# A change to a kernel

A Trainium2 kernel in raw Bass. Each change is traced through the code before it is run; then its result is given, and at the end why.

## The inputs

From the reference program:

~~~python
kernel_name = 'mk_gnn_preln_d1_gnn_r32_fc3a4d'
_drawn_inputs = setup_inputs
def setup_inputs(seed: int=0):
    np.random.seed(seed)
    _w = jnp.asarray
    def _rec_inputs():
        import jax
        import jax.numpy as jnp
        _gk = jax.random.key(seed)
        x = -0.0003713 + 1 * jax.random.normal(jax.random.fold_in(_gk, 1), (50000, 256), jnp.float32)
        src = jax.random.randint(jax.random.fold_in(_gk, 2), (25000,), 0, 50000, jnp.int32)
        dst = jax.random.randint(jax.random.fold_in(_gk, 3), (25000,), 0, 50000, jnp.int32)
        _o = jnp.argsort(dst, stable=True)
        src = src[_o]
        dst = dst[_o]
        edge_attr_64 = 0.000189758 + 1.00013 * jax.random.normal(jax.random.fold_in(_gk, 11), (25000, 64), jnp.float32)
        return (x, src, dst, edge_attr_64)
    x, src, dst, edge_attr_64 = _rec_inputs()
    def _L0_gnn_setup():
        import jax, jax.numpy as jnp
        import numpy as np
        N_NODES = 50000
        N_EDGES = 25000
        NODE_DIM = 256
        EDGE_DIM = 64
        HIDDEN = 512
        OUT_DIM = 256
        key = jax.random.key(seed)
        ks = jax.random.split(key, 6)
        node_features = jax.random.normal(ks[0], (N_NODES, NODE_DIM), dtype=jnp.float32)
        edge_index = jax.random.randint(ks[1], (2, N_EDGES), 0, N_NODES, dtype=jnp.int64)
        edge_features = jax.random.normal(ks[2], (N_EDGES, EDGE_DIM), dtype=jnp.float32)
        in_dim = EDGE_DIM + NODE_DIM
        W1 = jax.random.normal(ks[3], (in_dim, HIDDEN), dtype=jnp.float32) * (1.0 / np.sqrt(in_dim))
        b1 = jnp.zeros((HIDDEN,), dtype=jnp.float32)
        W2 = jax.random.normal(ks[4], (HIDDEN, OUT_DIM), dtype=jnp.float32) * (1.0 / np.sqrt(HIDDEN))
        b2 = jnp.zeros((OUT_DIM,), dtype=jnp.float32)
        return {'node_features': node_features, 'edge_index': edge_index, 'edge_features': edge_features, 'W1': W1, 'b1': b1, 'W2': W2, 'b2': b2}
    _L0_gnn_all = _L0_gnn_setup()
    _L0_gnn_in = {k: v for k, v in _L0_gnn_all.items() if k in ('W1', 'b1', 'W2', 'b2')}
    del _L0_gnn_all
    return {'x': x, 'src': src, 'dst': dst, 'edge_attr_64': edge_attr_64, 'L0_gnn_W1': _L0_gnn_in['W1'], 'L0_gnn_b1': _L0_gnn_in['b1'], 'L0_gnn_W2': _L0_gnn_in['W2'], 'L0_gnn_b2': _L0_gnn_in['b2']}
def setup_inputs(seed=0):
    import zlib
    import numpy as np
    out = dict(_drawn_inputs(seed))
    spreads = {'L0_gnn_b1': (0.0, 0.1), 'L0_gnn_b2': (0.0, 0.1)}
    factors = {}
    for name, (base, spread) in spreads.items():
        noise = np.random.default_rng([zlib.crc32(name.encode()), seed]).standard_normal(out[name].shape)
        drawn = base * np.exp(spread * noise) if base else spread * noise
        out[name] = jnp.asarray(drawn.astype(out[name].dtype))
    for name, factor in factors.items():
        out[name] = (out[name] * factor).astype(out[name].dtype)
    return out
~~~

## The kernel

This version passes the check below. Parts that the changes do not touch are left out, as marked.

~~~python
from contextlib import ExitStack
import concourse.bass as bass
from concourse import mybir
ALU = mybir.AluOpType
ACT = mybir.ActivationFunctionType
AX_X = mybir.AxisListType.X
F32 = mybir.dt.float32
F32R = mybir.dt.float32r
BF16 = mybir.dt.bfloat16
I32 = mybir.dt.int32
U32 = mybir.dt.uint32
P = 128
SUB = 4
TILE = SUB * P
EPS = 1e-5
def past(eng, sem, value):
    if not isinstance(value, int) or value > 0:
        eng.wait_ge(sem, value)
def build(nc, x, src, dst, edge_attr, w1, b1, w2, b2, out):
    N, D = x.shape
    E, DE = edge_attr.shape
    H = w1.shape[1]
    CD, CH = D // P, H // P
    assert w1.shape[0] == DE + D and w2.shape == (H, D) and 2 * DE == P and CD == 2 and CH == 4
    TILES = -(-N // TILE)
    LAST = N - TILE
    NEW = (TILES - 1) * TILE - LAST
    assert TILES % 2 == 0 and N % TILE
    EP, GR = 125, 10
    ER_ = E // EP
    GP = ER_ // GR
    assert EP * GP * GR == E
    KS = SUB + 1
    CAP = E - P
    SLOTS = E // EP
    NQ = 16
    BLOCKS = N // (EP * NQ)
    assert BLOCKS * EP * NQ == N
    with ExitStack() as ctx:
        def sb(name, shape, dt=F32):
            return ctx.enter_context(nc.sbuf_tensor(name, shape, dt))
        def ps(name, shape, dt=F32):
            return ctx.enter_context(nc.psum_tensor(name, shape, dt))
        def sem(name):
            return ctx.enter_context(nc.semaphore(name))
        ident = sb("ident", [P, P])
        iota_row = sb("iota_row", [P, P])
        part_id = sb("part_id", [P, 1])
        base = sb("base", [P, TILES, SUB])
# ... lines 50 to 53 left out
        b2_row = sb("b2_row", [P, D])
# ... lines 55 to 58 left out
        w1_hi = sb("w1_hi", [P, CD, H], F32R)
        w1_lo = sb("w1_lo", [P, CD, H], F32R)
        wa_hi = sb("wa_hi", [P, H], F32R)
        wb_lo = sb("wb_lo", [P, H], F32R)
# ... lines 63 to 78 left out
        flag_i = sb("flag_i", [1, 1], I32)
        X = [sb(f"X{b}", [P, SUB, D]) for b in range(2)]
        XB = [sb(f"XB{b}", [P, SUB, D]) for b in range(2)]
        O = [sb(f"O{b}", [P, SUB, D]) for b in range(2)]
        HN = [sb(f"HN{b}", [P, SUB, D]) for b in range(2)]
        stats = [sb(f"stats{b}", [P, SUB, 6]) for b in range(2)]
        mv = [sb(f"mv{b}", [P, SUB, 2]) for b in range(2)]
# ... lines 86 to 89 left out
        ER = [sb(f"ER{b}", [P, SUB, DE]) for b in range(2)]
        DW = [sb(f"DW{b}", [P, SUB], I32) for b in range(2)]
        rel = [sb(f"rel{b}", [P, SUB]) for b in range(2)]
        ES = [sb(f"ES{b}", [P, SUB, 2 * DE + 2], F32R) for b in range(2)]
        OH = [sb(f"OH{b}", [P, SUB, P], F32R) for b in range(2)]
        cnt = sb("cnt", [P, SUB])
        rcp = sb("rcp", [P, SUB])
        SS = sb("SS", [P, SUB, 2 * DE + 2])
        sums = sb("sums", [P, SUB, DE])
        AG = sb("AG", [P, SUB, DE])
        HT_hi = sb("HT_hi", [P, CD, TILE], F32R)
        HT_lo = sb("HT_lo", [P, CD, TILE], F32R)
        QA = sb("QA", [P, TILE], F32R)
        QB = sb("QB", [P, TILE], F32R)
        H1_hi = sb("H1_hi", [P, CH, TILE], F32R)
        H1_lo = sb("H1_lo", [P, CH, TILE], F32R)
        g_dst = sb("g_dst", [EP, 1], I32)
        g_dstf = sb("g_dstf", [EP, 1])
        g_row = sb("g_row", [EP, EP])
        g_same = sb("g_same", [EP, EP])
# ... lines 110 to 113 left out
        g_edges = sb("g_edges", [EP, DE + 1])
# ... lines 115 to 121 left out
        g_sums_dram = nc.dram_tensor("g_sums_dram", (N + EP, DE + 1), F32).ap()
        g_means_dram = nc.dram_tensor("g_means_dram", (N, DE), F32).ap()
        g_ids_dram = nc.dram_tensor("g_ids_dram", (N, 1), I32).ap()
        PH = [ps(f"PH{c}", [P, TILE]) for c in range(CD)]
        PA = ps("PA", [P, TILE])
        PS = ps("PS", [P, 2, 256])
        P1 = [ps(f"P1{i}", [P, TILE]) for i in range(2)]
        P2 = [ps(f"P2{i}", [P, 2 * D]) for i in range(2)]
        s_const = sem("s_const")
        s_w = [sem(f"s_w{i}") for i in range(4)]
        s_zero = sem("s_zero")
        s_dst = sem("s_dst")
        s_whi = sem("s_whi")
        s_wlo = sem("s_wlo")
# ... lines 136 to 139 left out
        s_start = sem("s_start")
        s_x = [sem(f"s_x{b}") for b in range(2)]
        s_win = [sem(f"s_win{b}") for b in range(2)]
        s_xb = sem("s_xb")
        s_stats = sem("s_stats")
        s_mv = sem("s_mv")
        s_pool = sem("s_pool")
        s_norm = sem("s_norm")
        s_ln = sem("s_ln")
        s_rel = sem("s_rel")
# ... lines 150 to 153 left out
        s_sc = sem("s_sc")
        s_cnt = sem("s_cnt")
        s_rcp = sem("s_rcp")
        s_hl = sem("s_hl")
        s_agg = sem("s_agg")
        s_th = sem("s_th")
        s_ta = sem("s_ta")
        s_hhi = sem("s_hhi")
        s_hlo = sem("s_hlo")
        s_qhi = sem("s_qhi")
        s_qlo = sem("s_qlo")
        s_l1 = sem("s_l1")
        s_1hi = sem("s_1hi")
        s_1lo = sem("s_1lo")
        s_l2 = sem("s_l2")
        s_half = sem("s_half")
        s_fin = sem("s_fin")
        s_out = [sem(f"s_out{b}") for b in range(2)]
# ... lines 172 to 177 left out
        s_gv = sem("s_gv")
        s_gp = sem("s_gp")
# ... lines 180 to 194 left out
            def load_x(t, b):
                past(sp, s_ln, SUB * (t - 1))
                past(sp, s_xb, t - 1)
                past(sp, s_elo, t - 1)
                past(sp, s_rel, t - 1)
                first = LAST if isinstance(t, int) and t == TILES - 1 else t * TILE
                rows = x[first:first + TILE, :] if isinstance(t, int) else x[bass.ds(first, TILE), :]
                sp.dma_start(X[b][:], rows.rearrange("(j p) d -> p j d", p=P)).then_inc(s_x[b], 16)
# ... lines 203 to 217 left out
            def store(t, b):
                sp.wait_ge(s_fin, SUB * t + SUB)
                if isinstance(t, int) and t == TILES - 1:
                    j, p = NEW // P, NEW % P
                    rows = out[N - TILE + NEW:N - TILE + (j + 1) * P, :]
                    sp.dma_start(rows, O[b][p:P, j, :]).then_inc(s_out[b], 16)
                    sp.dma_start(out[N - TILE + (j + 1) * P:N, :].rearrange("(j p) d -> p j d", p=P),
                                 O[b][:, j + 1:SUB, :]).then_inc(s_out[b], 16)
                else:
                    rows = out[t * TILE:(t + 1) * TILE, :] if isinstance(t, int) else out[bass.ds(t * TILE, TILE), :]
                    sp.dma_start(rows.rearrange("(j p) d -> p j d", p=P), O[b][:]).then_inc(s_out[b], 16)
# ... lines 229 to 257 left out
        def _(pool):
# ... lines 259 to 287 left out
            def norm(t, b):
                pool.wait_ge(s_mv, SUB * t + SUB)
                past(pool, s_ln, SUB * (t - 1))
                pool.tensor_tensor(veps[b][:], mv[b][:, :, 1], eps[:], ALU.add).then_inc(s_pool, 1)
                pool.tensor_scalar(negm[b][:], mv[b][:, :, 0], -1.0, None, ALU.mult).then_inc(s_pool, 1)
                pool.wait_ge(s_pool, 3 * t + 2)
                pool.tensor_tensor(rstd[b][:], veps[b][:], half[:], ALU.pow).then_inc(s_pool, 1)
                pool.wait_ge(s_pool, 3 * t + 3)
                pool.tensor_tensor(shift[b][:], negm[b][:], rstd[b][:], ALU.mult).then_inc(s_norm, 1)
            def edges(t, b):
                pool.wait_ge(s_ehi, t + 1)
                pool.tensor_tensor(ES[b][:, :, DE:2 * DE], ER[b][:], ES[b][:, :, 0:DE],
                                   ALU.subtract).then_inc(s_elo, 1)
            def residual_in(t, b):
                past(pool, s_fin, SUB * (t - 1))
                pool.wait_ge(s_x[b], 16 * (t // 2 + 1) if isinstance(t, int) else 8 * t + (16 - 8 * b))
                pool.tensor_tensor(XB[b][:], X[b][:], b2_row[:].unsqueeze(1).to_broadcast([P, SUB, D]),
                                   ALU.add).then_inc(s_xb, 1)
            def means(t):
                pool.wait_ge(s_sc, 2 * t + 2)
                pool.tensor_tensor(sums[:], SS[:, :, 0:DE], SS[:, :, DE:2 * DE], ALU.add).then_inc(s_hl, 1)
                pool.wait_ge(s_hl, t + 1)
                pool.wait_ge(s_rcp, t + 1)
                past(pool, s_ta, t)
                pool.tensor_tensor(AG[:], sums[:], rcp[:].unsqueeze(2).to_broadcast([P, SUB, DE]),
                                   ALU.mult).then_inc(s_agg, 1)
            pool.wait_ge(s_w[3], 48)
            pool.wait_ge(s_start, 1)
            flag = pool.value_load(flag_i[0:1, 0:1], min_val=0, max_val=1 << 20)
            with pool.If(flag != 0):
# ... lines 318 to 328 left out
                for a, z in pieces:
                    pool.dma_start(rows[:, a:z], zero[:, 0:z - a]).then_inc(s_gclear, 16)
                pool.iota(g_ids[:], pattern=[[1, N // EP]], base=0, channel_multiplier=N // EP).then_inc(s_gnum, 1)
                pool.wait_ge(s_gnum, 1)
                pool.dma_start(g_ids_dram.rearrange("(p r) o -> p (r o)", p=EP), g_ids[:]).then_inc(s_gid, 16)
# ... lines 334 to 336 left out
                with pool.Fori(0, SLOTS) as i:
# ... lines 338 to 341 left out
                    pool.indirect_dma_start(g_old[:], None, g_sums_dram[:, :],
                                            bass.IndirectOffsetOnAxis(ap=g_dst[:].bitcast(U32), axis=0)).then_inc(s_gold, 16)
                    pool.wait_ge(s_gv, 9 * i + 9)
                    pool.sem_inc(s_gstep, 1)
                    pool.indirect_dma_start(g_sums_dram[:, :],
                                            bass.IndirectOffsetOnAxis(ap=g_idx[:].bitcast(U32), axis=0),
                                            g_new[:], None).then_inc(s_gput, 16)
                    pool.wait_ge(s_gput, 16 * i + 16)
                with pool.Fori(0, BLOCKS) as i:
# ... lines 351 to 353 left out
                    pool.dma_start(g_means_dram[bass.ds(i * (EP * NQ), EP * NQ), :]
                                   .rearrange("(p q) d -> p q d", p=EP), g_mean[:]).then_inc(s_gout, 16)
                    pool.wait_ge(s_gout, 16 * i + 16)
            norm(0, 0)
            edges(0, 0)
            residual_in(0, 0)
            means(0)
            norm(1, 1)
            edges(1, 1)
            residual_in(1, 1)
            for t in range(2):
                means(t + 1)
                norm(t + 2, t % 2)
# ... lines 367 to 374 left out
            means(TILES - 1)
        @block.scalar
        def _(act):
            act.dma_start(b2_row[:], b2.rearrange("(o d) -> o d", o=1).to_broadcast([P, D])).then_inc(s_w[3], 16)
            act.dma_start(w1_raw[:], w1[DE:DE + D, :].rearrange("(c p) h -> p c h", p=P)).then_inc(s_w[0], 16)
            for a in range(2):
                act.dma_start(wa_raw[a * DE:(a + 1) * DE, :], w1[0:DE, :]).then_inc(s_w[1], 16)
            act.wait_ge(s_zero, 3)
            for p in (64, 96):
                act.dma_start(b1_raw[p:p + 1, :], b1.rearrange("(o h) -> o h", o=1)).then_inc(s_w[2], 16)
            for a in range(2):
                act.dma_start(w2_raw[:, 2 * a:2 * a + 2, :],
                              w2[2 * a * P:2 * (a + 1) * P, :].rearrange("(c p) d -> p c d", p=P)).then_inc(s_w[3], 16)
            def layernorm(t, b):
                past(act, s_th, 2 * (t - 1))
                act.wait_ge(s_norm, t + 1)
                for j in range(SUB):
                    act.activation(HN[b][:, j, :], X[b][:, j, :], ACT.Relu, bias=shift[b][:, j:j + 1],
                                   scale=rstd[b][:, j:j + 1]).then_inc(s_ln, 1)
            def edges_high(t, b):
                act.wait_ge(s_win[b], 128 * (t // 2 + 1) if isinstance(t, int) else 64 * t + (128 - 64 * b))
                past(act, s_sum, 2 * (t - 1))
                act.activation(ES[b][:, :, 0:DE], ER[b][:], ACT.Copy).then_inc(s_ehi, 1)
            def transposed_high(t):
                past(act, s_l1, CH * t)
                for c in range(CD):
                    act.wait_ge(s_th, 2 * t + c + 1)
                    act.activation(HT_hi[:, c, :], PH[c][:], ACT.Copy).then_inc(s_hhi, 1)
                act.wait_ge(s_ta, t + 1)
                act.activation(QB[0:DE, :], PA[0:DE, :], ACT.Copy).then_inc(s_qhi, 1)
                act.wait_ge(s_qhi, 2 * t + 1)
                act.activation(QA[0:DE, :], QB[0:DE, :], ACT.Copy).then_inc(s_qhi, 1)
            def sums_out(t, q):
                act.wait_ge(s_sum, 2 * t + q + 1)
                past(act, s_agg, t)
                act.activation(SS[:, 2 * q:2 * q + 2, :], PS[:, :, 0:2 * DE + 2], ACT.Copy).then_inc(s_sc, 1)
            def hidden_high(t, later=True):
                for m in range(CH):
                    act.wait_ge(s_l1, CH * t + m + 1)
                    if m == 0:
                        past(act, s_l2, SUB * t)
                    act.activation(H1_hi[:, m, :], P1[m % 2][:], ACT.Relu).then_inc(s_1hi, 1)
                    if m < 2 and later:
                        sums_out(t + 1, m)
            act.wait_ge(s_w[0], 16)
            act.activation(w1_hi[:], w1_raw[:], ACT.Copy).then_inc(s_whi, 1)
            act.wait_ge(s_w[1], 32)
            act.activation(wa_hi[:], wa_raw[:], ACT.Copy).then_inc(s_whi, 1)
            act.wait_ge(s_w[2], 32)
            act.activation(b1_hi[DE:P, :], b1_raw[DE:P, :], ACT.Copy).then_inc(s_whi, 1)
            act.activation(wb_lo[64:96, :], b1_raw[64:96, :], ACT.Copy).then_inc(s_whi, 1)
            act.wait_ge(s_w[3], 48)
            act.activation(w2_both[:, :, 0, :], w2_raw[:], ACT.Copy).then_inc(s_whi, 1)
            layernorm(0, 0)
            edges_high(0, 0)
            sums_out(0, 0)
            sums_out(0, 1)
            transposed_high(0)
            layernorm(1, 1)
            edges_high(1, 1)
            for t in range(2):
                hidden_high(t)
                transposed_high(t + 1)
                layernorm(t + 2, t % 2)
                edges_high(t + 2, t % 2)
            with act.Fori(1, TILES // 2 - 1) as i:
                for h in range(2):
                    hidden_high(2 * i + h)
                    transposed_high(2 * i + (h + 1))
                    layernorm(2 * i + (h + 2), h)
                    edges_high(2 * i + (h + 2), h)
            hidden_high(TILES - 2)
            transposed_high(TILES - 1)
            hidden_high(TILES - 1, later=False)
        @block.vector
        def _(dve):
            dve.wait_ge(s_dst, 48)
            dve.tensor_copy(lasts[:], dst_a[:].rearrange("p (g r) -> p g r", r=GR)[:, :, GR - 1]).then_inc(s_srch, 1)
            dve.tensor_tensor(falls[:], dst_a[:], dst_b[:], ALU.is_gt).then_inc(s_srch, 1)
            dve.wait_ge(s_srch, 2)
            dve.tensor_reduce(fall[:], falls[:], AX_X, ALU.max).then_inc(s_fall, 1)
            dve.wait_ge(s_const, 1)
            for g in range(GP):
                dve.tensor_scalar(below[:, g, :], thresholds[:].rearrange("p k t -> p (k t)"), lasts[:, g:g + 1],
                                  None, ALU.is_gt).then_inc(s_below, 1)
            found = PS[:].rearrange("p a b -> p (a b)")
            dve.wait_ge(s_found, 1)
            dve.tensor_scalar(start_f[:], found[0:1, 0:KS * TILES], float(GR), float(CAP), ALU.mult,
                              ALU.min).then_inc(s_srch, 1)
# ... lines 464 to 466 left out
            dve.tensor_copy(start_i[:], start_f[:]).then_inc(s_srch, 1)
            dve.tensor_tensor(reach[:], end_f[:], start_f[:, 0:SUB * TILES], ALU.subtract).then_inc(s_srch, 1)
            dve.wait_ge(s_srch, 6)
            dve.tensor_reduce(longest[:], reach[:], AX_X, ALU.max).then_inc(s_srch, 1)
            dve.wait_ge(s_srch, 7)
            dve.tensor_scalar(misfit[:], longest[:], float(P - GR), None, ALU.is_gt).then_inc(s_srch, 1)
            dve.wait_ge(s_srch, 8)
            dve.tensor_tensor(flag_f[:], PA[0:1, 0:1], misfit[:], ALU.add).then_inc(s_srch, 1)
            dve.wait_ge(s_srch, 9)
            dve.tensor_copy(flag_i[:], flag_f[:]).then_inc(s_start, 1)
            dve.wait_ge(s_whi, 5)
            dve.tensor_tensor(w1_lo[:], w1_raw[:], w1_hi[:], ALU.subtract).then_inc(s_wlo, 1)
            dve.tensor_tensor(wb_lo[0:DE, :], wa_raw[0:DE, :], wa_hi[0:DE, :], ALU.subtract).then_inc(s_wlo, 1)
            dve.tensor_tensor(wb_lo[96:P, :], b1_raw[96:P, :], b1_hi[96:P, :], ALU.subtract).then_inc(s_wlo, 1)
            dve.tensor_tensor(w2_both[:, :, 1, :], w2_raw[:], w2_both[:, :, 0, :], ALU.subtract).then_inc(s_wlo, 1)
            dve.wait_ge(s_start, 1)
            flag = dve.value_load(flag_i[0:1, 0:1], min_val=0, max_val=1 << 20)
            with dve.If(flag != 0):
                dve.wait_ge(s_const, 9)
                dve.tensor_copy(start_i[:], thresholds[0:1].rearrange("p k t -> p (k t)")).then_inc(s_gst, 1)
                with dve.Fori(0, SLOTS) as i:
                    dve.wait_ge(s_gin, 32 * i + 32)
                    dve.tensor_copy(g_dstf[:], g_dst[:]).then_inc(s_gv, 1)
                    dve.wait_ge(s_gv, 9 * i + 1)
                    dve.tensor_scalar(g_row[:], iota_row[0:EP, 0:EP], 0.0, g_dstf[:], ALU.mult, ALU.add).then_inc(s_gv, 1)
                    dve.wait_ge(s_gp, 2 * i + 1)
                    dve.tensor_scalar(g_same[:], PA[0:EP, 0:EP], g_dstf[:], None, ALU.is_equal).then_inc(s_gv, 1)
                    dve.tensor_scalar(g_earlier[:], iota_row[0:EP, 0:EP], part_id[0:EP, :], None, ALU.is_lt).then_inc(s_gv, 1)
                    dve.wait_ge(s_gv, 9 * i + 4)
                    dve.tensor_tensor(g_earlier[:], g_earlier[:], g_same[:], ALU.mult).then_inc(s_gv, 1)
                    dve.wait_ge(s_gv, 9 * i + 5)
                    dve.tensor_reduce(g_count[:], g_earlier[:], AX_X, ALU.max).then_inc(s_gv, 1)
                    dve.scalar_tensor_tensor(out=g_move[:], in0=part_id[0:EP, :], scalar=float(N), in1=g_dstf[:],
                                             op0=ALU.add, op1=ALU.subtract).then_inc(s_gv, 1)
                    dve.wait_ge(s_gv, 9 * i + 7)
                    dve.scalar_tensor_tensor(out=g_idx[:], in0=g_move[:], scalar=g_count[:], in1=g_dstf[:],
                                             op0=ALU.mult, op1=ALU.add).then_inc(s_gv, 1)
                    dve.wait_ge(s_gold, 16 * i + 16)
                    dve.wait_ge(s_gp, 2 * i + 2)
                    dve.tensor_tensor(g_new[:], g_old[:], PS[0:EP, 0, 0:DE + 1], ALU.add).then_inc(s_gv, 1)
                with dve.Fori(0, BLOCKS) as i:
                    dve.wait_ge(s_gn, 16 * i + 16)
                    dve.tensor_scalar(g_cnt[:], g_blk[:, :, DE:DE + 1], 1.0, None, ALU.max).then_inc(s_gnv, 1)
                    dve.wait_ge(s_gnv, 3 * i + 1)
                    dve.reciprocal(g_rcp[:], g_cnt[:]).then_inc(s_gnv, 1)
                    dve.wait_ge(s_gnv, 3 * i + 2)
                    dve.tensor_tensor(g_mean[:], g_blk[:, :, 0:DE], g_rcp[:].to_broadcast([EP, NQ, DE]),
                                      ALU.mult).then_inc(s_gnv, 1)
            def stat(t, b, js):
                if js[0] == 0:
                    dve.wait_ge(s_x[b], 16 * (t // 2 + 1) if isinstance(t, int) else 8 * t + (16 - 8 * b))
                    past(dve, s_mv, SUB * (t - 1))
                for j in js:
                    dve.bn_stats(stats[b][:, j, :], X[b][:, j, :]).then_inc(s_stats, 1)
            def aggregate(t, b):
                past(dve, s_norm, t - 1)
                dve.wait_ge(s_stats, SUB * t + SUB)
                ends(t, b)
                for j in range(SUB):
                    dve.bn_aggr(mv[b][:, j, :], stats[b][:, j, :]).then_inc(s_mv, 1)
            def ends(t, b):
                dve.wait_ge(s_win[b], 128 * (t // 2 + 1) if isinstance(t, int) else 64 * t + (128 - 64 * b))
                first = base[:, t, :] if isinstance(t, int) else base[:, bass.ds(t, 1), :].rearrange("p o j -> p (o j)")
                dve.tensor_tensor(rel[b][:], DW[b][:], first, ALU.subtract).then_inc(s_rel, 1)
            def onehot(t, b):
                dve.wait_ge(s_rel, t + 1)
                past(dve, s_sum, 2 * (t - 1))
                for j in range(SUB):
                    dve.tensor_scalar(OH[b][:, j, :], iota_row[:], rel[b][:, j:j + 1], None,
                                      ALU.is_equal).then_inc(s_oh, 1)
            def counts(t):
                dve.wait_ge(s_sc, 2 * t + 2)
                past(dve, s_agg, t)
                dve.tensor_scalar(cnt[:], SS[:, :, 2 * DE], 1.0, None, ALU.max).then_inc(s_cnt, 1)
                dve.wait_ge(s_cnt, t + 1)
                dve.reciprocal(rcp[:], cnt[:]).then_inc(s_rcp, 1)
            def transposed_low(t):
                for c in range(CD):
                    dve.wait_ge(s_hhi, 2 * t + c + 1)
                    dve.tensor_tensor(HT_lo[:, c, :], PH[c][:], HT_hi[:, c, :], ALU.subtract).then_inc(s_hlo, 1)
                dve.wait_ge(s_qhi, 2 * t + 1)
                dve.tensor_tensor(QA[DE:P, :], PA[0:DE, :], QB[0:DE, :], ALU.subtract).then_inc(s_qlo, 1)
            def hidden_low(t, m):
                dve.wait_ge(s_1hi, CH * t + m + 1)
                dve.scalar_tensor_tensor(out=H1_lo[:, m, :], in0=P1[m % 2][:], scalar=0.0, in1=H1_hi[:, m, :],
                                         op0=ALU.max, op1=ALU.subtract).then_inc(s_1lo, 1)
            def residual(t, b, j):
                dve.wait_ge(s_l2, SUB * t + j + 1)
                if j == 0:
                    dve.wait_ge(s_xb, t + 1)
                    past(dve, s_out[b], 16 * (t // 2) if isinstance(t, int) else 8 * t - 8 * b)
                dve.tensor_tensor(XB[b][:, j, :], P2[j % 2][:, D:2 * D], XB[b][:, j, :], ALU.add).then_inc(s_half, 1)
                dve.wait_ge(s_half, SUB * t + j + 1)
                dve.tensor_tensor(O[b][:, j, :], P2[j % 2][:, 0:D], XB[b][:, j, :], ALU.add).then_inc(s_fin, 1)
            def prepare(t, b):
                stat(t, b, range(SUB))
                aggregate(t, b)
                onehot(t, b)
            def step(t, b, later=True, latest=True):
                hidden_low(t, 0)
                if latest:
                    stat(t + 2, b, (0, 1))
                hidden_low(t, 1)
                if latest:
                    stat(t + 2, b, (2, 3))
                if later:
                    counts(t + 1)
                hidden_low(t, 2)
                if latest:
                    aggregate(t + 2, b)
                hidden_low(t, 3)
                if later:
                    transposed_low(t + 1)
                if latest:
                    onehot(t + 2, b)
                for j in range(SUB):
                    residual(t, b, j)
            dve.wait_ge(s_const, 9)
            prepare(0, 0)
            counts(0)
            transposed_low(0)
            prepare(1, 1)
            step(0, 0)
            step(1, 1)
            with dve.Fori(1, TILES // 2 - 1) as i:
# ... lines 592 to 596 left out
        def _(pe):
            found = PS[:].rearrange("p a b -> p (a b)")
            pe.wait_ge(s_const, 3)
            for g in range(GP):
# ... lines 601 to 603 left out
                if g == 0:
                    pe.wait_ge(s_fall, 1)
                    pe.matmul(PA[0:1, 0:1], ones_f[0:EP, :], fall[:], start=True, stop=True)
            last.then_inc(s_found, 1)
            pe.wait_ge(s_const, 14)
            pe.wait_ge(s_start, 1)
            flag = pe.value_load(flag_i[0:1, 0:1], min_val=0, max_val=1 << 20)
            with pe.If(flag != 0):
                with pe.Fori(0, SLOTS) as i:
                    pe.wait_ge(s_gv, 9 * i + 2)
                    pe.transpose(PA[0:EP, 0:EP], g_row[:], ident[0:EP, 0:EP]).then_inc(s_gp, 1)
                    pe.wait_ge(s_gv, 9 * i + 3)
                    pe.matmul(PS[0:EP, 0, 0:DE + 1], g_same[:], g_edges[:], start=True, stop=True).then_inc(s_gp, 1)
            def edge_sums(t, b, q):
                if q == 0:
                    pe.wait_ge(s_oh, SUB * t + SUB)
                    pe.wait_ge(s_elo, t + 1)
                past(pe, s_sc, 2 * t + q)
                for j in range(2):
                    k = 2 * q + j
                    last = pe.matmul(PS[:, j, 0:2 * DE + 2], OH[b][:, k, :], ES[b][:, k, :], start=True, stop=True)
                last.then_inc(s_sum, 1)
            def transposes(t, b):
                pe.wait_ge(s_ln, SUB * t + SUB)
                past(pe, s_hlo, 2 * t)
                for c in range(CD):
                    for j in range(SUB):
                        if c == CD - 1 and j == SUB - 1:
                            pe.wait_ge(s_agg, t + 1)
                            past(pe, s_qhi, 2 * t)
                            past(pe, s_qlo, t)
                        last = pe.transpose(PH[c][:, j * P:(j + 1) * P], HN[b][:, j, c * P:(c + 1) * P], ident[:])
                    last.then_inc(s_th, 1)
                for j in range(SUB):
                    last = pe.transpose(PA[0:DE, j * P:(j + 1) * P], AG[:, j, :], ident[:])
                last.then_inc(s_ta, 1)
            def layer1(t, m):
                if m == 0:
                    pe.wait_ge(s_hlo, 2 * t + 2)
                    pe.wait_ge(s_qlo, t + 1)
                    pe.wait_ge(s_qhi, 2 * t + 2)
                past(pe, s_1lo, CH * t + m - 1)
                cols = slice(m * P, (m + 1) * P)
                terms = []
                for c in range(CD):
                    terms += [(w1_hi[:, c, cols], HT_hi[:, c, :]), (w1_hi[:, c, cols], HT_lo[:, c, :]),
                              (w1_lo[:, c, cols], HT_hi[:, c, :])]
                terms += [(wa_hi[:, cols], QA[:]), (wb_lo[:, cols], QB[:])]
                for n, (w, a) in enumerate(terms):
                    last = pe.matmul(P1[m % 2][:], w, a, start=(n == 0), stop=(n == len(terms) - 1))
                last.then_inc(s_l1, 1)
            def layer2(t):
                for j in range(SUB):
                    past(pe, s_fin, SUB * t + j - 1)
                    rows = slice(j * P, (j + 1) * P)
                    for m in range(CH):
                        if j == 0:
                            pe.wait_ge(s_1lo, CH * t + m + 1)
                        pe.matmul(P2[j % 2][:], H1_hi[:, m, rows], w2_both[:, m, :, :].rearrange("p a d -> p (a d)"),
                                  start=(m == 0), stop=False)
                        last = pe.matmul(P2[j % 2][:, 0:D], H1_lo[:, m, rows], w2_both[:, m, 0, :],
                                         start=False, stop=(m == CH - 1))
                    last.then_inc(s_l2, 1)
            def step(t, b, later=True):
                layer1(t, 0)
                if later:
                    edge_sums(t + 1, 1 - b, 0)
                layer1(t, 1)
                if later:
                    edge_sums(t + 1, 1 - b, 1)
                layer1(t, 2)
                layer1(t, 3)
                if later:
                    transposes(t + 1, 1 - b)
                layer2(t)
            edge_sums(0, 0, 0)
            edge_sums(0, 0, 1)
            transposes(0, 0)
            pe.wait_ge(s_wlo, 4)
            step(0, 0)
            step(1, 1)
            with pe.Fori(1, TILES // 2 - 1) as i:
# ... lines 686 to 689 left out
_INS = ["x", "src", "dst", "edge_attr_64", "L0_gnn_W1", "L0_gnn_b1", "L0_gnn_W2", "L0_gnn_b2"]
def kernel(**inputs):
# ... lines 692 to 697 left out
    for name in _INS:
        a = _np.ascontiguousarray(inputs[name])
        arrays[f"in_{name}_dram"] = a
        args.append(nc.dram_tensor(f"in_{name}_dram", a.shape, _mybir.dt.from_np(a.dtype), kind="ExternalInput").ap())
    shape = arrays["in_x_dram"].shape
    args.append(nc.dram_tensor("out_0_dram", shape, _mybir.dt.float32, kind="ExternalOutput").ap())
# ... lines 704 to 707 left out
~~~

## The check

Each version is built for the chip and then run in the instruction-level simulator with its race detector on. The run must end, and the outputs must be finite and agree with the reference within bounds. A version can fail by a data race, a semaphore race, a deadlock, NaN or inf, wrong values, a read of memory that it has not written, or a refusal by the build. The simulator fills memory that was never written with NaN and refuses most reads of bytes that still belong to an earlier tile.

## Change 1, to the kernel above

~~~diff
--- before.py
+++ after.py
@@ -127,8 +127,11 @@
         PS = ps("PS", [P, 2, 256])
         P1 = [ps(f"P1{i}", [P, TILE]) for i in range(2)]
         P2 = [ps(f"P2{i}", [P, 2 * D]) for i in range(2)]
+        def bank(t, m):
+            return (P1 + P2)[m] if isinstance(t, int) and t == 0 else P1[m % 2]
         s_const = sem("s_const")
         s_w = [sem(f"s_w{i}") for i in range(4)]
+        s_b2 = sem("s_b2")
         s_zero = sem("s_zero")
         s_dst = sem("s_dst")
         s_whi = sem("s_whi")
@@ -311,7 +314,11 @@
                 past(pool, s_ta, t)
                 pool.tensor_tensor(AG[:], sums[:], rcp[:].unsqueeze(2).to_broadcast([P, SUB, DE]),
                                    ALU.mult).then_inc(s_agg, 1)
-            pool.wait_ge(s_w[3], 48)
+            for t in range(2):
+                norm(t, t)
+                if t == 0:
+                    pool.wait_ge(s_b2, 16)
+                residual_in(t, t)
             pool.wait_ge(s_start, 1)
             flag = pool.value_load(flag_i[0:1, 0:1], min_val=0, max_val=1 << 20)
             with pool.If(flag != 0):
@@ -354,13 +361,9 @@
                     pool.dma_start(g_means_dram[bass.ds(i * (EP * NQ), EP * NQ), :]
                                    .rearrange("(p q) d -> p q d", p=EP), g_mean[:]).then_inc(s_gout, 16)
                     pool.wait_ge(s_gout, 16 * i + 16)
-            norm(0, 0)
             edges(0, 0)
-            residual_in(0, 0)
             means(0)
-            norm(1, 1)
             edges(1, 1)
-            residual_in(1, 1)
             for t in range(2):
                 means(t + 1)
                 norm(t + 2, t % 2)
@@ -375,7 +378,7 @@
             means(TILES - 1)
         @block.scalar
         def _(act):
-            act.dma_start(b2_row[:], b2.rearrange("(o d) -> o d", o=1).to_broadcast([P, D])).then_inc(s_w[3], 16)
+            act.dma_start(b2_row[:], b2.rearrange("(o d) -> o d", o=1).to_broadcast([P, D])).then_inc(s_b2, 16)
             act.dma_start(w1_raw[:], w1[DE:DE + D, :].rearrange("(c p) h -> p c h", p=P)).then_inc(s_w[0], 16)
             for a in range(2):
                 act.dma_start(wa_raw[a * DE:(a + 1) * DE, :], w1[0:DE, :]).then_inc(s_w[1], 16)
@@ -400,6 +403,8 @@
                 for c in range(CD):
                     act.wait_ge(s_th, 2 * t + c + 1)
                     act.activation(HT_hi[:, c, :], PH[c][:], ACT.Copy).then_inc(s_hhi, 1)
+            def means_high(t):
+                past(act, s_l1, CH * t)
                 act.wait_ge(s_ta, t + 1)
                 act.activation(QB[0:DE, :], PA[0:DE, :], ACT.Copy).then_inc(s_qhi, 1)
                 act.wait_ge(s_qhi, 2 * t + 1)
@@ -413,7 +418,7 @@
                     act.wait_ge(s_l1, CH * t + m + 1)
                     if m == 0:
                         past(act, s_l2, SUB * t)
-                    act.activation(H1_hi[:, m, :], P1[m % 2][:], ACT.Relu).then_inc(s_1hi, 1)
+                    act.activation(H1_hi[:, m, :], bank(t, m)[:], ACT.Relu).then_inc(s_1hi, 1)
                     if m < 2 and later:
                         sums_out(t + 1, m)
             act.wait_ge(s_w[0], 16)
@@ -423,31 +428,52 @@
             act.wait_ge(s_w[2], 32)
             act.activation(b1_hi[DE:P, :], b1_raw[DE:P, :], ACT.Copy).then_inc(s_whi, 1)
             act.activation(wb_lo[64:96, :], b1_raw[64:96, :], ACT.Copy).then_inc(s_whi, 1)
-            act.wait_ge(s_w[3], 48)
+            act.wait_ge(s_w[3], 32)
             act.activation(w2_both[:, :, 0, :], w2_raw[:], ACT.Copy).then_inc(s_whi, 1)
             layernorm(0, 0)
+            transposed_high(0)
+            layernorm(1, 1)
             edges_high(0, 0)
             sums_out(0, 0)
             sums_out(0, 1)
-            transposed_high(0)
-            layernorm(1, 1)
+            means_high(0)
             edges_high(1, 1)
             for t in range(2):
                 hidden_high(t)
                 transposed_high(t + 1)
+                means_high(t + 1)
                 layernorm(t + 2, t % 2)
                 edges_high(t + 2, t % 2)
             with act.Fori(1, TILES // 2 - 1) as i:
                 for h in range(2):
                     hidden_high(2 * i + h)
                     transposed_high(2 * i + (h + 1))
+                    means_high(2 * i + (h + 1))
                     layernorm(2 * i + (h + 2), h)
                     edges_high(2 * i + (h + 2), h)
             hidden_high(TILES - 2)
             transposed_high(TILES - 1)
+            means_high(TILES - 1)
             hidden_high(TILES - 1, later=False)
         @block.vector
         def _(dve):
+            def stat(t, b, js):
+                if js[0] == 0:
+                    dve.wait_ge(s_x[b], 16 * (t // 2 + 1) if isinstance(t, int) else 8 * t + (16 - 8 * b))
+                    past(dve, s_mv, SUB * (t - 1))
+                for j in js:
+                    dve.bn_stats(stats[b][:, j, :], X[b][:, j, :]).then_inc(s_stats, 1)
+            def ends(t, b):
+                dve.wait_ge(s_win[b], 128 * (t // 2 + 1) if isinstance(t, int) else 64 * t + (128 - 64 * b))
+                first = base[:, t, :] if isinstance(t, int) else base[:, bass.ds(t, 1), :].rearrange("p o j -> p (o j)")
+                dve.tensor_tensor(rel[b][:], DW[b][:], first, ALU.subtract).then_inc(s_rel, 1)
+            def aggregate(t, b):
+                past(dve, s_norm, t - 1)
+                dve.wait_ge(s_stats, SUB * t + SUB)
+                if not isinstance(t, int):
+                    ends(t, b)
+                for j in range(SUB):
+                    dve.bn_aggr(mv[b][:, j, :], stats[b][:, j, :]).then_inc(s_mv, 1)
             dve.wait_ge(s_dst, 48)
             dve.tensor_copy(lasts[:], dst_a[:].rearrange("p (g r) -> p g r", r=GR)[:, :, GR - 1]).then_inc(s_srch, 1)
             dve.tensor_tensor(falls[:], dst_a[:], dst_b[:], ALU.is_gt).then_inc(s_srch, 1)
@@ -457,6 +483,8 @@
             for g in range(GP):
                 dve.tensor_scalar(below[:, g, :], thresholds[:].rearrange("p k t -> p (k t)"), lasts[:, g:g + 1],
                                   None, ALU.is_gt).then_inc(s_below, 1)
+            stat(0, 0, range(SUB))
+            aggregate(0, 0)
             found = PS[:].rearrange("p a b -> p (a b)")
             dve.wait_ge(s_found, 1)
             dve.tensor_scalar(start_f[:], found[0:1, 0:KS * TILES], float(GR), float(CAP), ALU.mult,
@@ -479,6 +507,57 @@
             dve.tensor_tensor(wb_lo[0:DE, :], wa_raw[0:DE, :], wa_hi[0:DE, :], ALU.subtract).then_inc(s_wlo, 1)
             dve.tensor_tensor(wb_lo[96:P, :], b1_raw[96:P, :], b1_hi[96:P, :], ALU.subtract).then_inc(s_wlo, 1)
             dve.tensor_tensor(w2_both[:, :, 1, :], w2_raw[:], w2_both[:, :, 0, :], ALU.subtract).then_inc(s_wlo, 1)
+            def counts(t):
+                dve.wait_ge(s_sc, 2 * t + 2)
+                past(dve, s_agg, t)
+                dve.tensor_scalar(cnt[:], SS[:, :, 2 * DE], 1.0, None, ALU.max).then_inc(s_cnt, 1)
+                dve.wait_ge(s_cnt, t + 1)
+                dve.reciprocal(rcp[:], cnt[:]).then_inc(s_rcp, 1)
+            def transposed_low(t):
+                for c in range(CD):
+                    dve.wait_ge(s_hhi, 2 * t + c + 1)
+                    dve.tensor_tensor(HT_lo[:, c, :], PH[c][:], HT_hi[:, c, :], ALU.subtract).then_inc(s_hlo, 1)
+            def means_low(t):
+                dve.wait_ge(s_qhi, 2 * t + 1)
+                dve.tensor_tensor(QA[DE:P, :], PA[0:DE, :], QB[0:DE, :], ALU.subtract).then_inc(s_qlo, 1)
+            def hidden_low(t, m):
+                dve.wait_ge(s_1hi, CH * t + m + 1)
+                dve.scalar_tensor_tensor(out=H1_lo[:, m, :], in0=bank(t, m)[:], scalar=0.0, in1=H1_hi[:, m, :],
+                                         op0=ALU.max, op1=ALU.subtract).then_inc(s_1lo, 1)
+            def residual(t, b, j):
+                dve.wait_ge(s_l2, SUB * t + j + 1)
+                if j == 0:
+                    dve.wait_ge(s_xb, t + 1)
+                    past(dve, s_out[b], 16 * (t // 2) if isinstance(t, int) else 8 * t - 8 * b)
+                dve.tensor_tensor(XB[b][:, j, :], P2[j % 2][:, D:2 * D], XB[b][:, j, :], ALU.add).then_inc(s_half, 1)
+                dve.wait_ge(s_half, SUB * t + j + 1)
+                dve.tensor_tensor(O[b][:, j, :], P2[j % 2][:, 0:D], XB[b][:, j, :], ALU.add).then_inc(s_fin, 1)
+            def step(t, b, later=True, latest=True):
+                hidden_low(t, 0)
+                if latest:
+                    stat(t + 2, b, (0, 1))
+                hidden_low(t, 1)
+                if latest:
+                    stat(t + 2, b, (2, 3))
+                if later:
+                    counts(t + 1)
+                hidden_low(t, 2)
+                if latest:
+                    aggregate(t + 2, b)
+                    if isinstance(t, int):
+                        ends(t + 2, b)
+                    onehot(t + 2, b)
+                hidden_low(t, 3)
+                if later:
+                    transposed_low(t + 1)
+                residual(t, b, 0)
+                if later:
+                    means_low(t + 1)
+                for j in range(1, SUB):
+                    residual(t, b, j)
+            stat(1, 1, range(SUB))
+            aggregate(1, 1)
+            transposed_low(0)
             dve.wait_ge(s_start, 1)
             flag = dve.value_load(flag_i[0:1, 0:1], min_val=0, max_val=1 << 20)
             with dve.If(flag != 0):
@@ -512,80 +591,19 @@
                     dve.wait_ge(s_gnv, 3 * i + 2)
                     dve.tensor_tensor(g_mean[:], g_blk[:, :, 0:DE], g_rcp[:].to_broadcast([EP, NQ, DE]),
                                       ALU.mult).then_inc(s_gnv, 1)
-            def stat(t, b, js):
-                if js[0] == 0:
-                    dve.wait_ge(s_x[b], 16 * (t // 2 + 1) if isinstance(t, int) else 8 * t + (16 - 8 * b))
-                    past(dve, s_mv, SUB * (t - 1))
-                for j in js:
-                    dve.bn_stats(stats[b][:, j, :], X[b][:, j, :]).then_inc(s_stats, 1)
-            def aggregate(t, b):
-                past(dve, s_norm, t - 1)
-                dve.wait_ge(s_stats, SUB * t + SUB)
-                ends(t, b)
-                for j in range(SUB):
-                    dve.bn_aggr(mv[b][:, j, :], stats[b][:, j, :]).then_inc(s_mv, 1)
-            def ends(t, b):
-                dve.wait_ge(s_win[b], 128 * (t // 2 + 1) if isinstance(t, int) else 64 * t + (128 - 64 * b))
-                first = base[:, t, :] if isinstance(t, int) else base[:, bass.ds(t, 1), :].rearrange("p o j -> p (o j)")
-                dve.tensor_tensor(rel[b][:], DW[b][:], first, ALU.subtract).then_inc(s_rel, 1)
             def onehot(t, b):
                 dve.wait_ge(s_rel, t + 1)
                 past(dve, s_sum, 2 * (t - 1))
                 for j in range(SUB):
                     dve.tensor_scalar(OH[b][:, j, :], iota_row[:], rel[b][:, j:j + 1], None,
                                       ALU.is_equal).then_inc(s_oh, 1)
-            def counts(t):
-                dve.wait_ge(s_sc, 2 * t + 2)
-                past(dve, s_agg, t)
-                dve.tensor_scalar(cnt[:], SS[:, :, 2 * DE], 1.0, None, ALU.max).then_inc(s_cnt, 1)
-                dve.wait_ge(s_cnt, t + 1)
-                dve.reciprocal(rcp[:], cnt[:]).then_inc(s_rcp, 1)
-            def transposed_low(t):
-                for c in range(CD):
-                    dve.wait_ge(s_hhi, 2 * t + c + 1)
-                    dve.tensor_tensor(HT_lo[:, c, :], PH[c][:], HT_hi[:, c, :], ALU.subtract).then_inc(s_hlo, 1)
-                dve.wait_ge(s_qhi, 2 * t + 1)
-                dve.tensor_tensor(QA[DE:P, :], PA[0:DE, :], QB[0:DE, :], ALU.subtract).then_inc(s_qlo, 1)
-            def hidden_low(t, m):
-                dve.wait_ge(s_1hi, CH * t + m + 1)
-                dve.scalar_tensor_tensor(out=H1_lo[:, m, :], in0=P1[m % 2][:], scalar=0.0, in1=H1_hi[:, m, :],
-                                         op0=ALU.max, op1=ALU.subtract).then_inc(s_1lo, 1)
-            def residual(t, b, j):
-                dve.wait_ge(s_l2, SUB * t + j + 1)
-                if j == 0:
-                    dve.wait_ge(s_xb, t + 1)
-                    past(dve, s_out[b], 16 * (t // 2) if isinstance(t, int) else 8 * t - 8 * b)
-                dve.tensor_tensor(XB[b][:, j, :], P2[j % 2][:, D:2 * D], XB[b][:, j, :], ALU.add).then_inc(s_half, 1)
-                dve.wait_ge(s_half, SUB * t + j + 1)
-                dve.tensor_tensor(O[b][:, j, :], P2[j % 2][:, 0:D], XB[b][:, j, :], ALU.add).then_inc(s_fin, 1)
-            def prepare(t, b):
-                stat(t, b, range(SUB))
-                aggregate(t, b)
-                onehot(t, b)
-            def step(t, b, later=True, latest=True):
-                hidden_low(t, 0)
-                if latest:
-                    stat(t + 2, b, (0, 1))
-                hidden_low(t, 1)
-                if latest:
-                    stat(t + 2, b, (2, 3))
-                if later:
-                    counts(t + 1)
-                hidden_low(t, 2)
-                if latest:
-                    aggregate(t + 2, b)
-                hidden_low(t, 3)
-                if later:
-                    transposed_low(t + 1)
-                if latest:
-                    onehot(t + 2, b)
-                for j in range(SUB):
-                    residual(t, b, j)
             dve.wait_ge(s_const, 9)
-            prepare(0, 0)
+            ends(0, 0)
+            onehot(0, 0)
+            ends(1, 1)
+            onehot(1, 1)
             counts(0)
-            transposed_low(0)
-            prepare(1, 1)
+            means_low(0)
             step(0, 0)
             step(1, 1)
             with dve.Fori(1, TILES // 2 - 1) as i:
@@ -606,14 +624,6 @@
                     pe.matmul(PA[0:1, 0:1], ones_f[0:EP, :], fall[:], start=True, stop=True)
             last.then_inc(s_found, 1)
             pe.wait_ge(s_const, 14)
-            pe.wait_ge(s_start, 1)
-            flag = pe.value_load(flag_i[0:1, 0:1], min_val=0, max_val=1 << 20)
-            with pe.If(flag != 0):
-                with pe.Fori(0, SLOTS) as i:
-                    pe.wait_ge(s_gv, 9 * i + 2)
-                    pe.transpose(PA[0:EP, 0:EP], g_row[:], ident[0:EP, 0:EP]).then_inc(s_gp, 1)
-                    pe.wait_ge(s_gv, 9 * i + 3)
-                    pe.matmul(PS[0:EP, 0, 0:DE + 1], g_same[:], g_edges[:], start=True, stop=True).then_inc(s_gp, 1)
             def edge_sums(t, b, q):
                 if q == 0:
                     pe.wait_ge(s_oh, SUB * t + SUB)
@@ -628,31 +638,35 @@
                 past(pe, s_hlo, 2 * t)
                 for c in range(CD):
                     for j in range(SUB):
-                        if c == CD - 1 and j == SUB - 1:
+                        if c == CD - 1 and j == SUB - 1 and not (isinstance(t, int) and t == 0):
                             pe.wait_ge(s_agg, t + 1)
                             past(pe, s_qhi, 2 * t)
                             past(pe, s_qlo, t)
                         last = pe.transpose(PH[c][:, j * P:(j + 1) * P], HN[b][:, j, c * P:(c + 1) * P], ident[:])
                     last.then_inc(s_th, 1)
+            def mean_transposes():
                 for j in range(SUB):
                     last = pe.transpose(PA[0:DE, j * P:(j + 1) * P], AG[:, j, :], ident[:])
                 last.then_inc(s_ta, 1)
-            def layer1(t, m):
+            def layer1_nodes(t, m):
                 if m == 0:
                     pe.wait_ge(s_hlo, 2 * t + 2)
+                past(pe, s_1lo, CH * t + m - 1)
+                cols = slice(m * P, (m + 1) * P)
+                for c in range(CD):
+                    pe.matmul(bank(t, m)[:], w1_hi[:, c, cols], HT_hi[:, c, :], start=(c == 0), stop=False)
+                    pe.matmul(bank(t, m)[:], w1_hi[:, c, cols], HT_lo[:, c, :], start=False, stop=False)
+                    pe.matmul(bank(t, m)[:], w1_lo[:, c, cols], HT_hi[:, c, :], start=False, stop=False)
+            def layer1_means(t, m):
+                if m == 0:
                     pe.wait_ge(s_qlo, t + 1)
                     pe.wait_ge(s_qhi, 2 * t + 2)
-                past(pe, s_1lo, CH * t + m - 1)
                 cols = slice(m * P, (m + 1) * P)
-                terms = []
-                for c in range(CD):
-                    terms += [(w1_hi[:, c, cols], HT_hi[:, c, :]), (w1_hi[:, c, cols], HT_lo[:, c, :]),
-                              (w1_lo[:, c, cols], HT_hi[:, c, :])]
-                terms += [(wa_hi[:, cols], QA[:]), (wb_lo[:, cols], QB[:])]
-                for n, (w, a) in enumerate(terms):
-                    last = pe.matmul(P1[m % 2][:], w, a, start=(n == 0), stop=(n == len(terms) - 1))
-                last.then_inc(s_l1, 1)
+                pe.matmul(bank(t, m)[:], wa_hi[:, cols], QA[:], start=False, stop=False)
+                pe.matmul(bank(t, m)[:], wb_lo[:, cols], QB[:], start=False, stop=True).then_inc(s_l1, 1)
             def layer2(t):
+                if isinstance(t, int) and t == 0:
+                    pe.wait_ge(s_1lo, CH)
                 for j in range(SUB):
                     past(pe, s_fin, SUB * t + j - 1)
                     rows = slice(j * P, (j + 1) * P)
@@ -665,21 +679,32 @@
                                          start=False, stop=(m == CH - 1))
                     last.then_inc(s_l2, 1)
             def step(t, b, later=True):
-                layer1(t, 0)
-                if later:
-                    edge_sums(t + 1, 1 - b, 0)
-                layer1(t, 1)
-                if later:
-                    edge_sums(t + 1, 1 - b, 1)
-                layer1(t, 2)
-                layer1(t, 3)
+                for m in range(CH):
+                    if not (isinstance(t, int) and t == 0):
+                        layer1_nodes(t, m)
+                    layer1_means(t, m)
+                    if m < 2 and later:
+                        edge_sums(t + 1, 1 - b, m)
                 if later:
                     transposes(t + 1, 1 - b)
+                    mean_transposes()
                 layer2(t)
+            transposes(0, 0)
+            pe.wait_ge(s_wlo, 4)
+            for m in range(CH):
+                layer1_nodes(0, m)
+            pe.wait_ge(s_start, 1)
+            flag = pe.value_load(flag_i[0:1, 0:1], min_val=0, max_val=1 << 20)
+            with pe.If(flag != 0):
+                with pe.Fori(0, SLOTS) as i:
+                    pe.wait_ge(s_gv, 9 * i + 2)
+                    pe.transpose(PA[0:EP, 0:EP], g_row[:], ident[0:EP, 0:EP]).then_inc(s_gp, 1)
+                    pe.wait_ge(s_gv, 9 * i + 3)
+                    pe.matmul(PS[0:EP, 0, 0:DE + 1], g_same[:], g_edges[:], start=True, stop=True).then_inc(s_gp, 1)
             edge_sums(0, 0, 0)
             edge_sums(0, 0, 1)
-            transposes(0, 0)
-            pe.wait_ge(s_wlo, 4)
+            pe.wait_ge(s_agg, 1)
+            mean_transposes()
             step(0, 0)
             step(1, 1)
             with pe.Fori(1, TILES // 2 - 1) as i:
~~~

### Trace

1. Hunks in diff order.
 - `bank(t, m)`: for the integer t = 0 it gives P1[0], P1[1], P2[0], P2[1]; otherwise P1[m % 2]. New semaphore `s_b2`.
 - Pool: `norm` and `residual_in` for tiles 0 and 1 move ahead of the `s_start` wait; the `s_w[3]` wait of 48 becomes `s_b2` 16.
 - ACT: the b2 load increments `s_b2`; `transposed_high` is split, with the QA/QB part in `means_high`; `hidden_high` reads `bank(t, m)`; `s_w[3]` 48 becomes 32; the prologue is reordered.
 - DVE: `stat`/`aggregate` for tile 0 go before the `s_found` wait, for tile 1 after the weight lows; `ends` is separated for integer t; `means_low` is separated; `transposed_low(0)` goes before the flag; `onehot` goes before `hidden_low(t, 3)`.
 - PE: the slow-path If moves after `transposes(0, 0)`, the wait `s_wlo` 4 and four `layer1_nodes(0, m)`; `layer1` is split into nodes and means; `layer2(0)` gains `pe.wait_ge(s_1lo, CH)`; `mean_transposes` is separated.

2. `s_b2`. One DMA increments it by 16 and Pool waits for 16, so the full count is one transfer. `s_w[3]` keeps the two w2 loads, 32 in all, and ACT waits for 32. The Trainium skill's DMA page says only the full count means the data landed; both waits are for full counts. The Pool reader of `b2_row` is `residual_in`, and `pool.wait_ge(s_b2, 16)` precedes its first call.

3. Early norms. `norm(0, 0)` waits `s_mv` 4, raised by the four `bn_aggr` of `aggregate(0, 0)`. That waits `s_stats` 4, raised by `stat(0, 0, ...)`, which waits `s_x[0]` 16. `load_x(0)` has thresholds -4, -1, -1, -1, all skipped by `past`. For t = 1 they are 0, skipped as well. Where SP calls these loads is left out (lines 203 to 217 and 229 to 257), so whether they precede SP's own wait on `s_start` cannot be read. Pool's `s_pool` thresholds are 2 and 3, then 5 and 6, as three increments per tile give. `eps` and `half` have their writers in left-out lines.

4. ACT prologue. `layernorm(0, 0)` waits `s_norm` 1 and gives `s_ln` 4. `transposed_high(0)` waits `s_th` 1 and 2; `past(act, s_l1, 0)` is skipped. `layernorm(1, 1)` has `past(act, s_th, 0)`, skipped, and waits `s_norm` 2. Can that close a cycle with DVE? `s_norm` 2 needs `s_mv` 8 from `aggregate(1, 1)`, which DVE issues after the five `s_whi`, all raised before `layernorm(0, 0)`, and after `s_start`'s own increment. `past(dve, s_norm, 0)` is skipped. No edge runs back to ACT's `layernorm(1, 1)`.

5. DVE before the flag. `transposed_low(0)` waits `s_hhi` 1 and 2, from ACT copies of PH[0] and PH[1], from PE's `transposes(0, 0)`. PE reaches those after `s_found` and `s_const` 14, with `s_ln` 4. The changed condition skips `s_agg` 1 for t = 0, so they do not depend on edge means. The low parts give `s_hlo` 2. DVE's weight lows give `s_wlo` 4. The node part of PE can therefore start.

6. PE node loop by hand. The lines are `for m in range(CH): layer1_nodes(0, m)` with CH = 4.
 - m = 0: waits `s_hlo` 2, met. `past(pe, s_1lo, CH * t + m - 1)` has 0 + 0 - 1 = -1, skipped. Six matmuls into P1[0].
 - m = 1: the threshold is 0, skipped. Six matmuls into P1[1].
 - m = 2: the threshold is 0 + 2 - 1 = 1. `past` emits a wait when the value is an int above 0, so PE executes `wait_ge(s_1lo, 1)`.
 - m = 3: the threshold would be 2.
 Is there an exemption for t = 0, given that m = 2 uses P2[0] and has no earlier reader to await? The line is unconditional; only `bank` distinguishes t = 0.

7. Who raises `s_1lo` first? The only increment is in `hidden_low`: `.then_inc(s_1lo, 1)`, first called as `hidden_low(0, 0)` inside DVE's `step(0, 0)`. It waits `s_1hi` 1. That comes from `hidden_high(0)` on ACT, which waits `s_l1` CH * 0 + 0 + 1 = 1. The only increment of `s_l1` is now at the end of `layer1_means`. Its first call is in PE's `step(0, 0)`, later in PE's program than the wait of m = 2. PE would have to pass `s_1lo >= 1` to issue the instruction on which `s_1lo` depends.

8. Could something else feed the chain? The initial value of `s_1lo` must be 0 for the later thresholds to count, and no other printed line increments `s_1lo`, `s_1hi` or `s_l1`. In the old code `layer1(0, 2)` had the same threshold 1, but `layer1(0, 0)` had already raised `s_l1` to 1 ahead of it in PE order, so ACT and DVE could advance. The split moves that increment behind the wait. The engines run their own streams, and the semaphore wait on PE's stream holds what follows it, so no schedule gets around it.

9. The state at the stop: PE at m = 2. DVE can finish `transposed_low(0)`, read the flag, and do `ends` and `onehot` for tiles 0 and 1, subject to the window loads. It then reaches `counts(0)`, waiting `s_sc` 2. ACT does `edges_high(0, 0)` and waits in `sums_out(0, 0)` for `s_sum` 1, which PE issues later still. Pool, after `edges(0, 0)`, waits in `means(0)` for `s_sc` 2. All four compute engines stand behind PE.

10. Could a race come first? P2 is not touched before the stop. PS is read as `found` by DVE, and its next PE write, in `edge_sums(0, 0, 0)`, lies beyond the stop. PA is read by `flag_f`, and its next PE write is beyond it too. PH[0] and PH[1] are written by the transposes and read by ACT behind `s_th`, then by DVE behind `s_hhi`, which also keeps the ACT and DVE reads of one bank apart. X[0] is read by DVE, ACT and Pool, and reads do not conflict with each other; `load_x` for tile 2 writes it again only behind `s_ln` 4 and `s_xb` 1, which cover these readers. XB is written by Pool alone. HN[1] and HN[0] are separate. None of these gives an unordered pair.

11. Build legality. `layer1_nodes` opens each bank with `start=(c == 0)`, where c = 0 marks the first matmul only, and the others have `start=False`; the four groups of t = 0 sit in four different tensors of 2 KiB each. The Trainium skill's PSUM page makes `first_mm` clear one bank only, so the open groups do not disturb each other. `onehot` is defined after `step` in DVE, but `step` is called after that definition, so the name resolves. `ends` is defined before the first call of `aggregate`. One more semaphore adds no visible pressure.

12. The places after the stop, briefly. `layer2(0)` waits `s_1lo` 4 before overwriting P2[0], which protects the last reader of P2 as `bank(0, 2)` and `bank(0, 3)`. `layer1_nodes(1, 0)` waits `s_1lo` 3. In `transposes(1, 1)` the `s_agg` 2, `s_qhi` 2 and `s_qlo` 1 waits are still present. These would matter only past the stop.

13. Weighing. The cycle of steps 6 and 7 is certain on every schedule and does not depend on the flag, since it precedes the flag's load on PE. If SP issues its x loads behind `s_start`, DVE would stop even earlier, again as a hang. Forecast: the run never ends, with PE waiting for `s_1lo` 1 in `layer1_nodes(0, 2)`.

Verdict before the run: it deadlocks (chance of passing: 2 in 100).

### Result

The version deadlocked.

~~~text
DeadlockException: Deadlock detected!
simulate(): machine quiescent with 40 timeline(s) still parked — deadlock:
  core 0 I-1536: parked on SemWait { wait: SyncWait { sync_type: semaphore, id: 130, ant_name: Some("s_sc"), wait_mode: sem_ge_imm, wait_value: Some(2), wait_reg: None }, receive_overhead_ns: 35 }
  core 0 I-1716: parked on SemWait { wait: SyncWait { sync_type: semaphore, id: 129, ant_name: Some("s_sum"), wait_mode: sem_ge_imm, wait_value: Some(1), wait_reg: None }, receive_overhead_ns: 8 }
  core 0 I-2127: parked on SemWait { wait: SyncWait { sync_type: semaphore, id: 130, ant_name: Some("s_sc"), wait_mode: sem_ge_imm, wait_value: Some(2), wait_reg: None }, receive_overhead_ns: 7 }
[cut]
~~~

## Trying a fix

Steps 6 and 7 found it. `s_sum` 1 is ACT's `sums_out(0, 0)`; the two `s_sc` 2 waits are Pool's `means(0)` and DVE's `counts(0)`, as in step 9. PE's own line is cut. Tile 0 needs no bank-reuse wait.

~~~diff
--- before.py
+++ after.py
@@ -652,5 +652,6 @@
                 if m == 0:
                     pe.wait_ge(s_hlo, 2 * t + 2)
-                past(pe, s_1lo, CH * t + m - 1)
+                if not (isinstance(t, int) and t == 0):
+                    past(pe, s_1lo, CH * t + m - 1)
                 cols = slice(m * P, (m + 1) * P)
                 for c in range(CD):
~~~

Tile 0 now opens four separate, unread banks, so PE reaches `edge_sums(0, 0, 0)` and then `layer1_means(0, 0)`, which raises `s_l1`. Reuse stays guarded: `layer2(0)` waits `s_1lo` 4 and `layer1_nodes(1, 0)` waits 3. The parked `s_sc` waits show that DVE got past its `s_x` waits. The patch leaves the order of the steady steps as it is; the remaining risk is a fault beyond the old stop or in left-out lines, which seems small. Chance of passing: 89 in 100.

The patched version passed the check.

The pass confirms that the guarded line was the only block in the simulator; the patched version was not run on a chip. The patch cures the fault: it drops a wait that tile 0 does not need and keeps it for every later tile. It gives up no part of the change. Alternatively, the prologue could open only m = 0 and 1 early, which would give up half of that hoist.

## Why change 1 failed

A wait may only name a count whose increments can happen without anything later in the waiting engine's own program. Before the change, `layer1(0, 0)` closed its group and raised `s_l1` before `layer1(0, 2)` waited, so the same threshold was safe.

A chip would hang too, since the debugging page of the Trainium skill lists unsatisfiable semaphore waits as a cause of hangs.

The trace in hindsight. The forecast was right, and steps 6 and 7 decided it. Step 3 left open where SP issues the x loads, and step 13 allowed an earlier stop there. ACT's place in `sums_out(0, 0)` shows that it had passed `layernorm(0, 0)`, `transposed_high(0)` and `layernorm(1, 1)`, so both x tiles had arrived and DVE had finished `aggregate(1, 1)`. The pass of the patched version settles, for the simulator, the places after the stop in step 12. No second fault appeared.

To carry over. When an accumulation group is split and the opening matmuls of several groups are hoisted ahead of the closing ones, check every wait in the opening half: the increment it awaits may now depend on a closing half later in the same engine's program.
